# A change to a kernel

A Trainium2 kernel in raw Bass. Each change is traced through the code before it is run; then its result is given, and at the end why.

## The inputs

From the reference program:

~~~python
kernel_name = 'mk_adaln_d1_jaxref_r8_1a29f8'
~~~

The reference program's inputs, by name, type and shape:

~~~text
L0_attn_x: float32 [16, 512, 128]
L0_attn_q_w: float32 [128, 128]
L0_attn_q_b: float32 [128]
L0_attn_k_w: float32 [128, 128]
L0_attn_k_b: float32 [128]
L0_attn_v_w: float32 [128, 128]
L0_attn_v_b: float32 [128]
L0_attn_o_w: float32 [128, 128]
L0_attn_o_b: float32 [128]
L0_attn_ln1_w: float32 [128]
L0_attn_ln1_b: float32 [128]
L0_attn_ln2_w: float32 [128]
L0_attn_ln2_b: float32 [128]
L0_attn_dec_w: float32 [128, 16]
L0_attn_dec_b: float32 [16]
L0_attn_f1_w: float32 [128, 512]
L0_attn_f1_b: float32 [512]
L0_attn_f2_w: float32 [512, 128]
L0_attn_f2_b: float32 [128]
L0_ffn_ew: float32 [6, 3]
L0_ffn_act_w: float32 [6]
L0_ffn_We: float32 [20, 128, 128]
L0_ffn_be: float32 [20, 128]
L0_ffn_Wq: float32 [6, 128, 128]
L0_ffn_Wk: float32 [6, 128, 128]
L0_ffn_Wv: float32 [6, 128, 128]
L0_ffn_Wo: float32 [6, 128, 128]
L0_ffn_ln_g: float32 [128]
L0_ffn_ln_b: float32 [128]
L0_c: float32 [16, 128]
L0_wmod: float32 [128, 768]
~~~

## The kernel

This version passes the check below. Parts that the changes do not touch are left out, as marked.

~~~python
import numpy as np
import concourse.bass as bass
from concourse import mybir
from contextlib import ExitStack
FP32 = mybir.dt.float32
BF16 = mybir.dt.bfloat16
ALU = mybir.AluOpType
ACT = mybir.ActivationFunctionType
AX = mybir.AxisListType
P = 128
B, T, D = 16, 512, 128
CH = T // P
LH, LK = 16, 8
# ... lines 14 to 16 left out
LW = 2 * LK
LR = LH // 4
NODES, MAX_PREV = 6, 5
MH, DH = 8, 16
MG = MH // 4
PARTS = 6
SROWS = PARTS * DH
# ... lines 24 to 50 left out
def modulation_phase(nc, a, mod_rows):
    ctx = ExitStack()
    with ctx:
        def sb(name, shape, dt=FP32):
            return ctx.enter_context(nc.sbuf_tensor("m_" + name, shape, dt))
        def sem(name):
            return ctx.enter_context(nc.semaphore("m_" + name))
# ... lines 58 to 61 left out
        ps = ctx.enter_context(nc.psum_tensor("m_ps", [P, 2, 512], FP32))
        loaded, exp_done, dve_done, mod_summed, stored = (sem(n) for n in ("loaded", "exp_done", "dve_done", "mod_summed", "stored"))
        gates = mod[:, 2::3, :]
        block = ctx.enter_context(nc.Block())
        @block.sync
        def _(sync):
            sync.dma_start(cT[:], a["c"].rearrange("b d -> d b"), allow_slow_non_contiguous=True).then_inc(loaded, 16)
            sync.dma_start(wmod[:], a["wmod"]).then_inc(loaded, 16)
# ... lines 70 to 73 left out
        def _(ac):
            ac.wait_ge(loaded, 32)
# ... lines 76 to 83 left out
        def _(ve):
# ... lines 85 to 89 left out
            ve.tensor_tensor(silu[:], cT[:], ex[:], ALU.mult).then_inc(dve_done, 1)
# ... lines 91 to 96 left out
            ve.tensor_scalar(sign[:], gates, 0.0, 2.0, ALU.is_ge, ALU.mult).then_inc(dve_done, 1)
            ve.scalar_tensor_tensor(size[:], gates, -1.0, gates, ALU.mult, ALU.max).then_inc(dve_done, 1)
            ve.wait_ge(dve_done, 9)
            ve.tensor_scalar(size[:], size[:], 0.25, None, ALU.max).then_inc(dve_done, 1)
            ve.wait_ge(dve_done, 10)
            ve.scalar_tensor_tensor(gates, sign[:], -1.0, size[:], ALU.add, ALU.mult).then_inc(dve_done, 1)
def decay_attention_phase(nc, a, mod_rows, x_mid):
    ctx = ExitStack()
    with ctx:
        def sb(name, shape, dt=FP32):
            return ctx.enter_context(nc.sbuf_tensor("a_" + name, shape, dt))
        def sems(name):
            return [ctx.enter_context(nc.semaphore(f"a_{name}{p}")) for p in range(2)]
        ident = sb("ident", [P, P])
        upto = sb("upto", [P, P])
        after = sb("after", [P, P])
        blockmask = sb("blockmask", [P, LH, LW])
        headmask = sb("headmask", [P, LH])
# ... lines 115 to 120 stand in the diff
        rows = sb("rows", [P, 3, D])
        decb = sb("decb", [P, LH])
        f1b = sb("f1b", [P, FC])
        qw, kw, vw = sb("qw", [P, D]), sb("kw", [P, D]), sb("vw", [P, D])
        decw = sb("decw", [P, LH])
        ow = sb("ow", [P, LR, D])
        f1w = sb("f1w", [P, FFN])
        f2w = sb("f2w", [P, FC, D])
        def two(name, shape, dt=FP32):
            return [sb(f"{name}{p}", shape, dt) for p in range(2)]
        x = two("x", [P, CH, D])
        modb = two("modb", [P, 3, D])
        stats, mv = two("stats", [P, CH, 6]), two("mv", [P, CH, 2])
        var, rstd = two("var", [P, CH, 1]), two("rstd", [P, CH, 1])
        minus_half = sb("minus_half", [P, CH, 1])
        xn, h, hn, hob = (two(n, [P, CH, D]) for n in ("xn", "h", "hn", "hob"))
        xnT = two("xnT", [P, T])
        hidden = two("hidden", [P, FC, T])
        tq, rq, tk, rk = ([hidden[p][:, i, :] for p in range(2)] for i in range(4))
        phiq, phik = two("phiq", [P, T]), two("phik", [P, T])
        zb, ez, lnz, ll = (two(n, [P, CH, LH]) for n in ("zb", "ez", "lnz", "ll"))
        ll3 = two("ll3", [P, CH, 3, 32])
        llrep = two("llrep", [P, CH, LH, LK])
        vaug = two("vaug", [P, CH, LH + 1, LW])
        cum3 = two("cum3", [96, T], BF16)
        cumr = two("cumr", [96, T])
        e1t, e2t = two("e1t", [P, T]), two("e2t", [P, T])
        etok = two("etok", [P, 2, CH, LH])
        attnT = two("attnT", [P, LR, T])
        kf, kb = ([attnT[p][:, i, :].rearrange("p (c h k) -> p c h k", c=CH, h=LH) for p in range(2)] for i in range(2))
        st = two("st", [P, 6, LH, LW])
        stp = two("stp", [P, 6, LR, 4, 32])
        qf, qb = two("qf", [P, T]), two("qb", [P, T])
        qm = two("qm", [P, 2, T])
        absd, dec, at = two("absd", [P, 2, T]), two("dec", [P, 2, T]), two("at", [P, 2, T])
        un, rden = two("un", [P, T]), two("rden", [P, T])
        ps = ctx.enter_context(nc.psum_tensor("a_ps", [P, 8, T], FP32))
        def bank(p, n):
            return ps[:, 4 * p + n, :]
# ... lines 160 to 165 stand in the diff
        def norm(tag):
            return [tag + s for s in ("stats", "aggr", "eps", "out")]
        V = Steps(sems("vector_steps"), norm("ln1") + norm("ln2") + ["tq", "tk", "zb", "vaug", "ll", "ll3", "llrep",
                  "ct1", "ct2", "ct3", "ct4", "kf", "kb", "s1", "r2", "s2", "s3", "r1", "r0"]
                  + sum([([f"un{i // 4 - 1}"] if i and i % 4 == 0 else []) + [f"at{i}"] + ([f"div{(i - 6) // 4}"] if i >= 6 and i % 4 == 2 else []) for i in heads], [])
                  + [f"un{LR - 1}", f"div{LR - 1}", "x1"] + norm("ln3") + ["y"])
        S = Steps(sems("scalar_steps"), ["xnT", "rq", "rk", "eq", "ek", "ez", "lnz", "e1t", "e2t", "etok"]
                  + sum([[f"abs{i}", f"dec{i}"] for i in heads], [])
                  + ["xn2T"] + [f"gelu{m}" for m in range(FC)])
        G = Steps(sems("gpsimd_steps"), ["ln1rstd", "h1", "h", "ln2rstd", "hob", "phiq", "phik", "qf", "qb", "mask0"]
                  + [f"sp{i}" for i in range(6)]
                  + sum([[f"mask{i}"] + ([f"attn{i // 4 - 2}"] if i >= 8 and i % 4 == 0 else []) for i in heads[1:]], [])
                  + [f"attn{LR - 2}", f"attn{LR - 1}", "ln3rstd", "x1f", "gy", "xo"])
        M = Steps(sems("tensor_steps"), ["tr1", "qT", "kT", "dec", "v", "ct", "ce1", "ce2", "tok", "ktok",
                  "F01", "F2G3", "G12", "diff0", "scores0", "inter0"]
# ... lines 181 to 194 stand in the diff
            ]
            for dst, src in loads:
                sync.dma_start(dst[:], src, allow_slow_non_contiguous=True).then_inc(ld_const, 16)
            for i, n in enumerate(("ln1_w", "ln1_b", "ln2_w", "ln2_b", "q_b", "k_b")):
                sync.dma_start(cols[:, i:i + 1], a[n].rearrange("(p a) -> p a", a=1)).then_inc(ld_const, 16)
            for i, n in enumerate(("v_b", "o_b", "f2_b")):
                sync.dma_start(rows[:, i, :], a[n].rearrange("(a n) -> a n", a=1).broadcast_to([P, D])).then_inc(ld_const, 16)
            sync.dma_start(decb[:], a["dec_b"].rearrange("(a n) -> a n", a=1).broadcast_to([P, LH])).then_inc(ld_const, 16)
            for steps in (M, V, S, G):
                steps.start(sync)
            for p in range(2):
                sync.sem_inc(x_stored[p], 16)
            sync.wait_ge(pads_zero, 1)
            for g in range(4):
                src = a["o_w"].rearrange("(r g v) n -> g v r n", g=4, v=LK)[g]
                sync.dma_start(ow[32 * g:32 * g + LK, :, :], src).then_inc(ld_const, 16)
            with sync.Fori(0, B // 2) as it:
                for p in range(2):
# ... lines 213 to 215 left out
                    sync.dma_start(modb[p][:], mod_rows[bass.ds(b, 1), 0:3 * D].rearrange("a (k n) -> a k n", k=3).broadcast_to([P, 3, D])).then_inc(x_loaded[p], 16)
# ... lines 217 to 223 left out
        def _(gp):
# ... lines 225 to 229 left out
            def s_h(it, p):
                gp.wait_ge(x_loaded[p], it * 32 + 32)
                gp.wait_ge(V.sem[p], V.at("ln1out", it))
                gp.tensor_tensor(xn[p][:], xn[p][:], modb[p][:, 1:2, :].broadcast_to([P, CH, D]), ALU.mult).then_inc(G.sig(p, "h1"), 1)
                gp.wait_ge(G.sem[p], G.at("h1", it))
                gp.tensor_tensor(h[p][:], xn[p][:], modb[p][:, 0:1, :].broadcast_to([P, CH, D]), ALU.add).then_inc(G.sig(p, "h"), 1)
            def s_hob(it, p):
                inverse_root(it, p, "ln2")
                gp.tensor_tensor(hob[p][:], h[p][:], rows[:, 1:2, :].broadcast_to([P, CH, D]), ALU.add).then_inc(G.sig(p, "hob"), 1)
# ... lines 239 to 243 left out
            def s_q(it, p):
                gp.wait_ge(G.sem[p], G.at("phiq", it))
                gp.wait_ge(S.sem[p], S.at("e2t", it))
                gp.tensor_tensor(qf[p][:], phiq[p][:], e1t[p][:], ALU.mult).then_inc(G.sig(p, "qf"), 1)
                gp.tensor_tensor(qb[p][:], phiq[p][:], e2t[p][:], ALU.mult).then_inc(G.sig(p, "qb"), 1)
            def s_mask(i):
                def go(it, p):
                    if i >= 2:
                        gp.wait_ge(M.sem[p], M.at(f"scores{i - 2}", it))
                    gp.tensor_tensor(qm[p][:, i % 2, :], phiq[p][:], headmask[:, i:i + 1].broadcast_to([P, T]), ALU.mult).then_inc(G.sig(p, f"mask{i}"), 1)
                return go
            def s_states(it, p):
                for i, name in enumerate(("s1", "s2", "s3", "r0", "r1", "r2")):
                    gp.wait_ge(V.sem[p], V.at(name, it))
                    gp.tensor_tensor(stp[p][:, i].rearrange("p r g w -> p (r g) w")[:, :, 0:LW], st[p][:, i], blockmask[:], ALU.mult).then_inc(G.sig(p, f"sp{i}"), 1)
            def s_attn(r):
                def go(it, p):
                    gp.wait_ge(V.sem[p], V.at(f"div{r}", it))
                    gp.tensor_tensor(attnT[p][:, r, :], un[p][:], rden[p][:], ALU.mult).then_inc(G.sig(p, f"attn{r}"), 1)
                return go
            def s_x1f(it, p):
                inverse_root(it, p, "ln3")
                gp.tensor_tensor(hob[p][:], h[p][:], rows[:, 2:3, :].broadcast_to([P, CH, D]), ALU.add).then_inc(G.sig(p, "x1f"), 1)
            def s_out(it, p):
                gp.wait_ge(V.sem[p], V.at("y", it))
                gp.tensor_tensor(hn[p][:], hn[p][:], modb[p][:, 2:3, :].broadcast_to([P, CH, D]), ALU.mult).then_inc(G.sig(p, "gy"), 1)
                gp.wait_ge(G.sem[p], G.at("gy", it))
                gp.tensor_tensor(xn[p][:], hn[p][:], x[p][:], ALU.add).then_inc(G.sig(p, "xo"), 1)
            for p in range(2):
                gp.memset(ll3[p][:], 0.0)
                gp.memset(stp[p][:], 0.0)
                gp.memset(vaug[p][:, :, 0:LH, :], 1.0)
                gp.memset(vaug[p][:, :, LH:LH + 1, :], 0.0)
            gp.memset(minus_half[:], -0.5)
            gp.memset(ow[:], 0.0).then_inc(pads_zero, 1)
            gp.wait_ge(ld_const, N_CONST)
# ... lines 280 to 285 left out
        def _(ve):
            def norm_steps(it, p, tag, src, dst, eps):
# ... lines 288 to 298 left out
                for c in range(CH):
                    ins = ve.tensor_scalar(dst[:, c, :], src[:, c, :], mv[p][:, c, 0:1], rstd[p][:, c, :], ALU.subtract, ALU.mult)
# ... lines 301 to 308 left out
            def s_qk(it, p):
# ... lines 310 to 314 left out
                ve.tensor_tensor(zb[p][:], bank(p, 3)[:, 0:CH * LH].rearrange("p (c h) -> p c h", c=CH),
                                 decb[:].rearrange("p (a h) -> p a h", a=1).broadcast_to([P, CH, LH]), ALU.add).then_inc(V.sig(p, "zb"), 1)
                ve.wait_ge(M.sem[p], M.at("v", it))
                ve.tensor_tensor(vaug[p][:, :, 0:LH, 0:LK], bank(p, 0).rearrange("p (c h v) -> p c h v", c=CH, h=LH),
                                 rows[:, 0:1, :].rearrange("p a (h v) -> p a h v", h=LH).broadcast_to([P, CH, LH, LK]), ALU.add).then_inc(V.sig(p, "vaug"), 1)
            def s_ll(it, p):
                ve.wait_ge(S.sem[p], S.at("lnz", it))
                ve.tensor_scalar(ll[p][:], lnz[p][:], -1.0, float(np.log(LAM_MIN)), ALU.mult, ALU.max).then_inc(V.sig(p, "ll"), 1)
                ve.wait_ge(V.sem[p], V.at("ll", it))
                ve.tensor_copy(ll3[p][:, :, :, 0:LH], ll[p][:].rearrange("p c (a h) -> p c a h", a=1).broadcast_to([P, CH, 3, LH])).then_inc(V.sig(p, "ll3"), 1)
                ve.tensor_copy(llrep[p][:], ll[p][:].rearrange("p c (h a) -> p c h a", a=1).broadcast_to([P, CH, LH, LK])).then_inc(V.sig(p, "llrep"), 1)
# ... lines 326 to 335 left out
            def s_ktok(it, p):
# ... lines 337 to 339 left out
                for i, (dst, name) in enumerate(((kf[p], "kf"), (kb[p], "kb"))):
                    fade = etok[p][:, 1 - i].rearrange("p c (h a) -> p (c h) a", a=1).broadcast_to([P, CH * LH, LK])
                    ve.tensor_tensor(dst.rearrange("p c h k -> p (c h) k"), keys, fade, ALU.mult).then_inc(V.sig(p, name), 1)
            def s_states(it, p):
                def flat(ap):
                    return ap.rearrange("p h w -> p (h w)")
                half = LH * LW
# ... lines 347 to 352 left out
                ve.scalar_tensor_tensor(flat(st[p][:, 1]), flat(st[p][:, 0]), e[1], bank(p, 0)[:, half:2 * half], ALU.mult, ALU.add).then_inc(V.sig(p, "s2"), 1)
                ve.wait_ge(V.sem[p], V.at("s2", it))
                ve.scalar_tensor_tensor(flat(st[p][:, 2]), flat(st[p][:, 1]), e[2], bank(p, 1)[:, 0:half], ALU.mult, ALU.add).then_inc(V.sig(p, "s3"), 1)
                ve.wait_ge(M.sem[p], M.at("G12", it))
                ve.scalar_tensor_tensor(flat(st[p][:, 4]), flat(st[p][:, 5]), e[2], bank(p, 2)[:, half:2 * half], ALU.mult, ALU.add).then_inc(V.sig(p, "r1"), 1)
                ve.wait_ge(V.sem[p], V.at("r1", it))
                ve.scalar_tensor_tensor(flat(st[p][:, 3]), flat(st[p][:, 4]), e[1], bank(p, 2)[:, 0:half], ALU.mult, ALU.add).then_inc(V.sig(p, "r0"), 1)
            def s_at(i):
                def go(it, p):
# ... lines 362 to 365 left out
                    ve.tensor_tensor(at[p][:, i % 2, :], bank(p, 0), dec[p][:, i % 2, :], ALU.mult).then_inc(V.sig(p, f"at{i}"), 1)
                return go
            def s_un(r):
                def go(it, p):
# ... lines 370 to 373 left out
                    ve.tensor_scalar(un[p][:], bank(p, 1), floor[:], None, ALU.max).then_inc(V.sig(p, f"un{r}"), 1)
                return go
            def s_div(r):
                def go(it, p):
                    ve.wait_ge(M.sem[p], M.at(f"den{r}", it))
                    if r:
                        ve.wait_ge(G.sem[p], G.at(f"attn{r - 1}", it))
                    ve.reciprocal(rden[p][:], bank(p, 2)).then_inc(V.sig(p, f"div{r}"), 1)
                return go
            def s_x1(it, p):
                ve.wait_ge(M.sem[p], M.at("oproj", it))
                ve.wait_ge(G.sem[p], G.at("hob", it))
                ve.tensor_tensor(h[p][:], chunked(bank(p, 0)), hob[p][:], ALU.add).then_inc(V.sig(p, "x1"), 1)
                ve.wait_ge(V.sem[p], V.at("x1", it))
                norm_steps(it, p, "ln3", h[p], hn[p], 1e-5)
            def s_y(it, p):
                ve.wait_ge(M.sem[p], M.at("f2", it))
                ve.wait_ge(G.sem[p], G.at("x1f", it))
# ... lines 392 to 397 stand in the diff
                    for p in range(2):
                        stage(it, p)
        @block.scalar
        def _(ac):
            def s_xnT(it, p):
                ac.wait_ge(M.sem[p], M.at("tr1", it))
                ac.activation(xnT[p][:], bank(p, 0), ACT.Identity, bias=cols[:, 1:2], scale=cols[:, 0:1]).then_inc(S.sig(p, "xnT"), 1)
            def s_phi(it, p):
                ac.wait_ge(M.sem[p], M.at("kT", it))
                ac.wait_ge(V.sem[p], V.at("tq", it))
                ac.activation(rq[p], bank(p, 1), ACT.Relu, bias=cols[:, 4:5]).then_inc(S.sig(p, "rq"), 1)
                ac.wait_ge(V.sem[p], V.at("tk", it))
                ac.activation(rk[p], bank(p, 2), ACT.Relu, bias=cols[:, 5:6]).then_inc(S.sig(p, "rk"), 1)
                ac.activation(tq[p], tq[p], ACT.Exp).then_inc(S.sig(p, "eq"), 1)
                ac.activation(tk[p], tk[p], ACT.Exp).then_inc(S.sig(p, "ek"), 1)
# ... lines 413 to 417 left out
            def s_fades(it, p):
# ... lines 419 to 423 left out
                ac.activation(etok[p][:].rearrange("p a c h -> p (a c h)"), bank(p, 2)[:, 0:2 * CH * LH], ACT.Exp).then_inc(S.sig(p, "etok"), 1)
# ... lines 425 to 440 left out
            ac.wait_ge(ld_const, N_CONST)
# ... lines 442 to 447 left out
        def _(pe):
            def transposes(dst, src):
                for c in range(CH):
                    ins = pe.transpose(dst[:, c * P:(c + 1) * P], src[:, c * P:(c + 1) * P], ident[:])
# ... lines 452 to 456 left out
            def s_proj(it, p):
# ... lines 458 to 460 left out
                for c in range(CH):
                    ins = pe.matmul(bank(p, 3)[:, c * LH:(c + 1) * LH], xnT[p][:, c * P:(c + 1) * P], decw[:], start=True, stop=True)
# ... lines 463 to 466 left out
            def s_cum(it, p):
# ... lines 468 to 478 left out
                for n, tri in ((0, upto), (1, after)):
                    ins = pe.matmul(bank(p, 2)[:, n * CH * LH:(n + 1) * CH * LH], tri[:], ll[p][:].rearrange("p c h -> p (c h)"), start=True, stop=True)
# ... lines 481 to 485 left out
            def s_sums(it, p):
                half = LH * LW
                def one(dst, keys, c):
                    return pe.matmul(dst, keys[:, c].rearrange("p h k -> p (h k)"),
                                     vaug[p][:, c, 0:LH, :].rearrange("p h w -> p (h w)"), start=True, stop=True)
# ... lines 491 to 498 left out
            def diff_scores(it, p, i):
                pe.wait_ge(S.sem[p], S.at(f"abs{i - 1}" if i else "etok", it))
                for c in range(CH):
                    cs = slice(c * P, (c + 1) * P)
                    pe.matmul(bank(p, 3)[:, cs], pick[:, i, :], cum3[p][:, cs], start=True, stop=False, skip_group_check=True)
                    ins = pe.matmul(bank(p, 3)[:, cs], cum3[p][:, cs], unpick[:, i, :], start=False, stop=True, skip_group_check=True)
# ... lines 505 to 531 left out
            def den(it, p, r):
                pe.wait_ge(V.sem[p], V.at(f"un{r}", it))
                pe.wait_ge(V.sem[p], V.at(f"div{r - 1}" if r else "r0", it))
                pe.matmul(bank(p, 2), denrow[:], un[p][:], start=True, stop=True).then_inc(M.sig(p, f"den{r}"), 1)
# ... lines 536 to 548 left out
            def s_last(it, p):
                intra(it, p, LH - 1)
# ... lines 551 to 555 left out
                    for r in rounds:
                        ins = pe.matmul(bank(p, 0)[:, c * D:(c + 1) * D], attnT[p][:, r, c * P:(c + 1) * P], ow[:, r, :],
                                        start=(r == 0), stop=(r == LR - 1))
                ins.then_inc(M.sig(p, "oproj"), 1)
            def s_tr2(it, p):
                pe.wait_ge(V.sem[p], V.at("ln3out", it))
                transposes(bank(p, 1), hn[p][:].rearrange("p c n -> p (c n)")).then_inc(M.sig(p, "tr2"), 1)
            def s_f1(it, p):
                pe.wait_ge(S.sem[p], S.at("xn2T", it))
                for m in range(FC):
                    pe.matmul(bank(p, (2 + m) % 4), f1w[:, m * P:(m + 1) * P], xnT[p][:], start=True, stop=True).then_inc(M.sig(p, f"f1_{m}"), 1)
            def s_f2(it, p):
                pe.wait_ge(S.sem[p], S.at(f"gelu{FC - 1}", it))
                for c in range(CH):
                    for m in range(FC):
                        ins = pe.matmul(bank(p, 2)[:, c * D:(c + 1) * D], hidden[p][:, m, c * P:(c + 1) * P], f2w[:, m, :],
# ... lines 572 to 577 stand in the diff
                    for p in range(2):
                        stage(it, p)
class Count:
    def __init__(self, sem, events, slots, by=1):
        self.sem, self.events, self.slots, self.by = sem, events, slots, by
    def start(self, eng):
        eng.sem_inc(self.sem, self.by)
    def at(self, it, s, k=0):
        if s < 0:
            return it * (self.slots * self.events * self.by) + self.by
        return it * (self.slots * self.events * self.by) + (s * self.events + k + 2) * self.by
def chain_weights(nc, a, w):
    ctx = ExitStack()
    with ctx:
        def sb(name, shape, dt=FP32):
            return ctx.enter_context(nc.sbuf_tensor("w_" + name, shape, dt))
        ident = sb("ident", [P, P])
# ... lines 595 to 603 left out
        ps = ctx.enter_context(nc.psum_tensor("w_ps", [P, 8, 512], FP32))
        loaded = ctx.enter_context(nc.semaphore("w_loaded"))
        sem = [[ctx.enter_context(nc.semaphore("w_" + n))] for n in ("tensor_steps", "vector_steps")]
        M = Steps(sem[0], ["turned", "joined", "biases", "bo"])
        V = Steps(sem[1], ["ordered", "turned", "joined", "biases", "wo", "bo"])
        block = ctx.enter_context(nc.Block())
        n_loads = [0]
        @block.sync
        def _(sync):
            def load(dst, src):
                n_loads[0] += 16
                sync.dma_start(dst, src, allow_slow_non_contiguous=True).then_inc(loaded, 16)
            load(ident[:], a["c_ident"])
            load(beT[:], a["be"].rearrange("e d -> d e"))
            load(ew[:], a["ew"].rearrange("(x c) k -> x c k", x=1).broadcast_to([P, NODES, 3]))
            load(aw[:], a["act_w"].rearrange("(x c) -> x c", x=1).broadcast_to([P, NODES]))
# ... lines 620 to 629 left out
            sync.wait_ge(loaded, n_loads[0])
        ALL = 16 * (8 + 3 * NODES)
        @block.tensor
        def _(pe):
            pe.wait_ge(loaded, ALL)
            for k in range(2):
                for c in range(NODES):
                    n = k * NODES + c
                    ins = pe.transpose(ps[:, n // 4, (n % 4) * P:(n % 4 + 1) * P], edge[:, k, c, :], ident[:])
# ... lines 639 to 656 left out
        def _(ve):
            ve.wait_ge(loaded, ALL)
            for c in range(NODES):
                for dst, src in ((w["wq"], edge_q), (wkd, wkv[:, 0])):
                    ins = ve.tensor_copy(dst[:, c, :].rearrange("p (d h) -> p d h", h=MH), src[:, c, :].rearrange("p (h d) -> p d h", h=MH))
# ... lines 662 to 665 left out
            for k in range(2):
                for c in range(NODES):
                    n = k * NODES + c
                    ins = ve.tensor_scalar((w["wk"], w["wv"])[k][:, c, :], ps[:, 3 + n // 4, (n % 4) * P:(n % 4 + 1) * P],
                                           ew[:, c, 1 + k:2 + k], None, ALU.mult)
            ins.then_inc(V.sig(0, "joined"), 1)
            ve.wait_ge(M.sem[0], M.at("biases", 0))
            ve.tensor_tensor(w["bk"][:], ps[:, 6, 0:NODES], ew[:, :, 1], ALU.mult)
            for c, (edges, _) in enumerate(WIRING):
                ve.tensor_scalar(w["bq"][:, c:c + 1], beT[:, edges[0]:edges[0] + 1], ew[:, c, 0:1], None, ALU.mult)
                ve.tensor_copy(w["eq"][:, c:c + 1], ew[:, c, 0:1])
            ve.tensor_tensor(bv[:], ps[:, 6, NODES:2 * NODES], ew[:, :, 2], ALU.mult).then_inc(V.sig(0, "biases"), 1)
            for c in range(NODES):
                ins = ve.tensor_scalar(w["wo"][:, c, :], wo[:, c, :], aw[:, c:c + 1], None, ALU.mult)
# ... lines 680 to 685 left out
RING = 4
PRING = 3
SCALE = DH ** -0.5
def node_chain_phase(nc, a, w, mod_rows, x_mid, out):
    ctx = ExitStack()
    with ctx:
        def sb(name, shape, dt=FP32):
            return ctx.enter_context(nc.sbuf_tensor("b_" + name, shape, dt))
        counts = []
        def count(name, events, slots=SLOTS, by=1):
            counts.append(Count(ctx.enter_context(nc.semaphore("b_" + name)), events, slots, by))
            return counts[-1]
        ident, identb = sb("ident", [P, P]), sb("identb", [P, P], BF16)
# ... lines 699 to 702 left out
        node = [[sb(f"node{n}_{i}", [P, T]) for i in range(5)] for n in range(LANES)]
        stats, mv, var, rstd = sb("stats", [P, CH, 6]), sb("mv", [P, CH, 2]), sb("var", [P, CH, 1]), sb("rstd", [P, CH, 1])
        hx = [sb(f"hx{n}", [P, CH, D]) for n in range(2)]
        qf, kf, rest = sb("qf", [P, T]), sb("kf", [P, T]), sb("rest", [P, T])
        qp, kp = ([sb(f"{n}{i}", [P, 3, T], BF16) for i in range(2)] for n in ("qp", "kp"))
        qst, kst = ([sb(f"{n}{i}", [SROWS + 2, MH, T], BF16) for i in range(RING)] for n in ("qst", "kst"))
        vaug = [sb(f"vaug{i}", [P, CH, MH, 2 * DH]) for i in range(RING)]
        mx = [sb(f"mx{i}", [P, MH, CH]) for i in range(2)]
        nm = [sb(f"nm{g}", [P, CH, 2, 4], BF16) for g in range(MG)]
        nrow = [sb(f"nrow{g}", [8, T], BF16) for g in range(MG)]
        prob = [sb(f"prob{i}", [P, 4, T]) for i in range(PRING)]
        ctxu = [sb(f"ctxu{g}", [P, T]) for g in range(MG)]
        rden = sb("rden", [P, CH, 4, 1])
        ctxn, ctxT = sb("ctxn", [P, CH, D]), sb("ctxT", [P, T])
        ps = ctx.enter_context(nc.psum_tensor("b_ps", [P, 8, T], FP32))
        s1_bank = [ps[:, n, :] for n in range(2)]
# ... lines 719 to 724 stand in the diff
        h_rstd, h_scaled, h_ready, h_turned, n0_ready = (count(n, 1, LANES) for n in
                                                         ("h_rstd", "h_scaled", "h_ready", "h_turned", "n0_ready"))
        o_turned, o_stats, o_aggr, o_eps, o_norm = (count(n, 1, LANES) for n in ("o_turned", "o_stats", "o_aggr", "o_eps", "o_norm"))
        o_rstd, o_gain, o_scaled, o_ready = (count(n, e, LANES) for n, e in (("o_rstd", 1), ("o_gain", 1), ("o_scaled", 2), ("o_ready", 1)))
        k_raw, q_raw, qq_raw, v_raw = (count(n, 1) for n in ("k_raw", "q_raw", "qq_raw", "v_raw"))
        k_ready, q_ready, qq_ready, v_ready = (count(n, 1) for n in ("k_ready", "q_ready", "qq_ready", "v_ready"))
        k_split, q_split = count("k_split", 4), count("q_split", 4)
        k_stacked, q_stacked = ([count(f"{n}{i}", PARTS, SLOTS // 2, 16) for i in range(2)] for n in ("k_stacked", "q_stacked"))
        s1_done, max_done = count("s1_done", MH * CH), count("max_done", MH * CH)
        max_split, max_turned, max_row = count("max_split", 2 * MG), count("max_turned", MG), count("max_row", MG)
        max_stacked = [count(f"max_stacked{g}", 1, by=16) for g in range(MG)]
        UNITS = MG * CH
# ... lines 737 to 743 stand in the diff
        def tile(s, n):
            return node[lane(s)][TILE[n]]
        def valid(s):
            return 0 <= s < SLOTS
        def last_node(s):
            return valid(s) and s >= SLOTS - LANES
        TIMES = range(-3, SLOTS + 1)
        def wait_node(eng, it, s, n):
            if n < 0:
                eng.wait_ge(n0_ready.sem, n0_ready.at(it, lane(s)))
            else:
                eng.wait_ge(node_ready.sem, node_ready.at(it, n * LANES + lane(s)))
# ... lines 756 to 766 stand in the diff
                sync.wait_ge(split.sem, split.at(it, s, 3))
                for i, part in enumerate(order):
                    src = parts[s % 2][:, part, :]
                    sync.dma_start(dst[s % RING][i * DH:(i + 1) * DH], src).then_inc(done[s % 2].sem, 16)
            def store_max(it, s, g):
                sync.wait_ge(max_row.sem, max_row.at(it, s, g))
                for_h = qst[s % RING][SROWS:SROWS + 2, 4 * g:4 * g + 4, :]
                sync.dma_start(for_h, nrow[g][:]).then_inc(max_stacked[g].sem, 16)
            with sync.Fori(0, B // LANES) as it:
                for n in range(LANES):
                    b = sync.snap(it * LANES + n)
                    sync.wait_ge(stored[n].sem, stored[n].at(it, -1))
                    sync.dma_start(xm[n][:], x_mid[bass.ds(b, 1)].rearrange("a (c p) n -> (a p) c n", p=P)).then_inc(x_in[n].sem, 16)
                    sync.dma_start(modb[n][:], mod_rows[bass.ds(b, 1), 3 * D:6 * D].rearrange("a (k n) -> a k n", k=3).broadcast_to([P, 3, D])).then_inc(x_in[n].sem, 16)
                for t in TIMES:
                    if valid(t):
                        store_max(it, t, 1)
                    if valid(t + 2):
                        stack(it, t + 2, kp, K_PART, k_split, kst, k_stacked)
                        stack(it, t + 2, qp, Q_PART, q_split, qst, q_stacked)
                    if valid(t + 1):
                        store_max(it, t + 1, 0)
                    if last_node(t - 1):
                        s = t - 1
                        n = lane(s)
                        b = sync.snap(it * LANES + n)
                        sync.wait_ge(o_ready.sem, o_ready.at(it, n))
                        sync.dma_start(out[bass.ds(b, 1)].rearrange("a (c p) n -> (a p) c n", p=P), hx[n % 2][:]).then_inc(stored[n].sem, 16)
            for n in range(LANES):
                sync.wait_ge(stored[n].sem, stored[n].at(B // LANES, -1))
        @block.gpsimd
        def _(gp):
            gp.memset(minus_half[:], -0.5)
            for i in range(RING):
                gp.memset(vaug[i][:], 1.0)
# ... lines 802 to 807 stand in the diff
                gp.tensor_tensor(rstd[:], var[:], minus_half[:], ALU.pow).then_inc(h_rstd.sem, 1)
                gp.wait_ge(h_out.sem, h_out.at(it, n))
                gp.tensor_tensor(hx[n % 2][:], hx[n % 2][:], modb[n][:, 1:2, :].broadcast_to(rows), ALU.mult).then_inc(h_scaled.sem, 1)
                gp.wait_ge(h_scaled.sem, h_scaled.at(it, n))
                gp.tensor_tensor(hx[n % 2][:], hx[n % 2][:], modb[n][:, 0:1, :].broadcast_to(rows), ALU.add).then_inc(h_ready.sem, 1)
            def split(it, s, ready, whole, parts, stacked, done, before):
                gp.wait_ge(ready.sem, ready.at(it, s))
                gp.wait_ge(stacked[s % 2].sem, stacked[s % 2].at(it, (s - 2) // 2, PARTS - 1))
                p = parts[s % 2]
                z = zero[:].broadcast_to([P, T])
                gp.tensor_tensor(p[:, 0, :], whole[:], z, ALU.add).then_inc(done.sem, 1)
                gp.wait_ge(done.sem, done.at(it, s, 0))
                gp.wait_ge(before[0].sem, before[0].at(it, before[1], 3))
                gp.tensor_tensor(rest[:], whole[:], p[:, 0, :], ALU.subtract).then_inc(done.sem, 1)
                gp.wait_ge(done.sem, done.at(it, s, 1))
                gp.tensor_tensor(p[:, 1, :], rest[:], z, ALU.add).then_inc(done.sem, 1)
                gp.wait_ge(done.sem, done.at(it, s, 2))
                gp.wait_ge(s2_done.sem, s2_done.at(it, s - RING, 2 * UNITS - 1))
                gp.tensor_tensor(p[:, 2, :], rest[:], p[:, 1, :], ALU.subtract).then_inc(done.sem, 1)
            def output(it, s):
# ... lines 828 to 830 left out
                gp.tensor_tensor(modb[n][:, 0:1, :], modb[n][:, 2:3, :], gain[:], ALU.mult)
                gp.tensor_tensor(modb[n][:, 1:2, :], modb[n][:, 2:3, :], shift[:], ALU.mult).then_inc(o_gain.sem, 1)
                gp.wait_ge(o_gain.sem, o_gain.at(it, n))
                gp.tensor_tensor(xm[n][:], xm[n][:], modb[n][:, 1:2, :].broadcast_to(rows), ALU.add).then_inc(o_scaled.sem, 1)
                gp.wait_ge(o_norm.sem, o_norm.at(it, n))
                gp.tensor_tensor(hx[n % 2][:], hx[n % 2][:], modb[n][:, 0:1, :].broadcast_to(rows), ALU.mult).then_inc(o_scaled.sem, 1)
                gp.wait_ge(o_scaled.sem, o_scaled.at(it, n, 1))
                gp.tensor_tensor(hx[n % 2][:], hx[n % 2][:], xm[n][:], ALU.add).then_inc(o_ready.sem, 1)
            with gp.Fori(0, B // LANES) as it:
                for n in range(LANES):
                    input_norm(it, n)
                for t in TIMES:
                    if valid(t + 3):
                        split(it, t + 3, k_ready, kf, kp, k_stacked, k_split, (q_split, t + 2))
                        split(it, t + 3, qq_ready, qf, qp, q_stacked, q_split, (k_split, t + 3))
                    if last_node(t - 1):
# ... lines 847 to 852 stand in the diff
                for c in range(CH):
                    ins = ve.bn_stats(stats[:, c, :], src[:, c, :])
                ins.then_inc(stats_c.sem, 1)
                ve.wait_ge(stats_c.sem, stats_c.at(it, n))
                ve.memset(spare[:], 0.0)
                for c in range(CH):
                    ins = ve.bn_aggr(mv[:, c, :], stats[:, c, :])
                ins.then_inc(aggr_c.sem, 1)
                ve.wait_ge(aggr_c.sem, aggr_c.at(it, n))
                ve.tensor_scalar(var[:], mv[:, :, 1:2], eps, None, ALU.add).then_inc(eps_c.sem, 1)
                ve.wait_ge(rstd_c.sem, rstd_c.at(it, n))
                for c in range(CH):
                    ins = ve.tensor_scalar(dst[:, c, :], src[:, c, :], mv[:, c, 0:1], rstd[:, c, :], ALU.subtract, ALU.mult)
                ins.then_inc(out_c.sem, 1)
            def input_norm(it, n):
                ve.wait_ge(x_in[n].sem, x_in[n].at(it, 0))
# ... lines 869 to 875 left out
            def split_max(it, s, g):
# ... lines 877 to 879 left out
                ve.tensor_scalar(nm[g][:, :, 0, :], m, -1.0, None, ALU.mult).then_inc(max_split.sem, 1)
                ve.wait_ge(max_split.sem, max_split.at(it, s, 2 * g))
                ve.scalar_tensor_tensor(nm[g][:, :, 1, :], m, -1.0, nm[g][:, :, 0, :], ALU.mult, ALU.subtract).then_inc(max_split.sem, 1)
            def normalise(it, s, g):
# ... lines 884 to 889 left out
                ve.tensor_tensor(ctxn[:, :, 64 * g:64 * g + 64].rearrange("p c (h d) -> p c h d", h=4),
                                 misc.rearrange("p (c h w) -> p c h w", c=CH, h=4)[:, :, :, 0:DH],
                                 rden[:].broadcast_to([P, CH, 4, DH]), ALU.mult).then_inc(ctx_norm.sem, 1)
# ... lines 893 to 897 left out
            def values(it, s):
                ve.wait_ge(v_raw.sem, v_raw.at(it, s))
                ve.wait_ge(pv_done.sem, pv_done.at(it, s - RING, UNITS - 1))
                ve.tensor_copy(vaug[s % RING][:, :, :, 0:DH], misc.rearrange("p (c h d) -> p c h d", c=CH, h=MH)).then_inc(v_ready.sem, 1)
# ... lines 902 to 929 left out
        def _(ac):
            ac.wait_ge(loaded, N_CONST)
# ... lines 932 to 954 left out
            def max_rows(it, s, g):
                ac.wait_ge(max_turned.sem, max_turned.at(it, s, g))
                ac.wait_ge(max_stacked[g].sem, max_stacked[g].at(it, s - 1))
                ac.activation(nrow[g][:], misc.bitcast(BF16)[0:8, 0:T], ACT.Copy).then_inc(max_row.sem, 1)
# ... lines 959 to 974 left out
                            context(it, t - 1, 1)
                        if hs == 1 and valid(t + 3):
                            keys(it, t + 3)
                        if hs == 2 and valid(t):
                            max_rows(it, t, 1)
                        if hs == 6 and valid(t - 1):
                            context_back(it, t - 1)
                        if hs == 9 and valid(t):
                            context(it, t, 0)
                        if hs == 9 and valid(t + 1):
                            max_rows(it, t + 1, 0)
                        if hs == 10 and valid(t + 3):
                            node_queries(it, t + 3)
                        if hs == 12 and valid(t + 3):
                            head_queries(it, t + 3)
# ... lines 990 to 996 stand in the diff
                    c, s0, k0 = free[0]
                    pe.wait_ge(c.sem, c.at(it, s0, k0))
                free[0] = (reader, s, k)
            def transposes(src):
                for c in range(CH):
                    ins = pe.transpose(misc[:, c * P:(c + 1) * P], src[:, c * P:(c + 1) * P], ident[:])
                return ins
            def first_node(it, n):
                shared(it, n0_ready, n)
                pe.wait_ge(h_ready.sem, h_ready.at(it, n))
                transposes(hx[n % 2][:].rearrange("p c n -> p (c n)")).then_inc(h_turned.sem, 1)
            def scores_by_query(it, s, hs):
                h = hs // 2
                for k in (2 * hs, 2 * hs + 1):
                    if k == 0:
                        pe.wait_ge(k_stacked[s % 2].sem, k_stacked[s % 2].at(it, s // 2, PARTS - 1))
                        pe.wait_ge(q_stacked[s % 2].sem, q_stacked[s % 2].at(it, s // 2, PARTS - 1))
                    m = s * MH * CH + k - 2
                    pe.wait_ge(max_done.sem, max_done.at(it, m // (MH * CH) if m >= 0 else -1, m % (MH * CH)))
                    c = k % CH
                    pe.matmul(s1_bank[k % 2], qst[s % RING][0:SROWS, h, c * P:(c + 1) * P], kst[s % RING][0:SROWS, h, :],
                              start=True, stop=True).then_inc(s1_done.sem, 1)
            def scores_by_key(it, s, hs):
# ... lines 1020 to 1025 left out
                for j in range(2):
                    h = 4 * g + 2 * (hs % 2) + j
                    ins = pe.matmul(s2_bank[hs % 2][:, j, :], kst[s % RING][:, h, c * P:(c + 1) * P], qst[s % RING][:, h, :],
                                    start=True, stop=True)
                ins.then_inc(s2_done.sem, 1)
            def weigh_values(it, s, u):
# ... lines 1032 to 1039 left out
                for j in range(4):
                    ins = pe.matmul(ctx_bank[32 * j:32 * j + 32, :], vaug[s % RING][:, c, 4 * g + j, :], prob[(UNITS * s + u) % PRING][:, j, :],
                                    start=(c == 0), stop=(c == CH - 1))
                ins.then_inc(pv_done.sem, 1)
            def turn_max(it, s, g):
                shared(it, max_row, s, g)
                pe.wait_ge(max_split.sem, max_split.at(it, s, 2 * g + 1))
                for c in range(CH):
                    ins = pe.transpose(misc.bitcast(BF16)[0:8, c * P:(c + 1) * P], nm[g][:, c].rearrange("p a h -> p (a h)"), identb[:])
# ... lines 1049 to 1124 left out
                            turn_context(it, t, 0)
                        if hs == 14 and valid(t + 3):
                            values(it, t + 3)
def build(nc, a, out):
    mod_rows = nc.dram_tensor("mod_rows", (B, 6 * D), FP32, kind="Internal").ap()
    x_mid = nc.dram_tensor("x_mid", (B, T, D), FP32, kind="Internal").ap()
    modulation_phase(nc, a, mod_rows)
    decay_attention_phase(nc, a, mod_rows, x_mid)
    ctx = ExitStack()
    with ctx:
        w = {n: ctx.enter_context(nc.sbuf_tensor("chain_" + n, [P, NODES, D], FP32)) for n in ("wqe", "wq", "wk", "wv", "wo")}
        w |= {n: ctx.enter_context(nc.sbuf_tensor("chain_" + n, [P, NODES], FP32)) for n in ("bq", "bk", "bo", "eq")}
        chain_weights(nc, a, w)
        node_chain_phase(nc, a, w, mod_rows, x_mid, out)
_ATTN = ["x", "q_w", "q_b", "k_w", "k_b", "v_w", "v_b", "o_w", "o_b", "ln1_w", "ln1_b", "ln2_w", "ln2_b",
# ... lines 1140 to 1163 stand in the diff
    from concourse.bass_utils import run_bass_kernel_spmd
    nc = bacc.Bacc("TRN2", target_bir_lowering=False, num_devices=1)
    given = {n: inputs["L0_attn_" + n] for n in _ATTN}
    given |= {n: inputs["L0_ffn_" + n] for n in _CHAIN}
    given |= {"c": inputs["L0_c"], "wmod": inputs["L0_wmod"]}
    given |= constants()
    arrays, aps = {}, {}
    for name, value in given.items():
        arrays[f"in_{name}"] = v = np.ascontiguousarray(value)
        aps[name] = nc.dram_tensor(f"in_{name}", v.shape, mybir.dt.from_np(v.dtype), kind="ExternalInput").ap()
    out = nc.dram_tensor("out", (B, T, D), FP32, kind="ExternalOutput").ap()
    build(nc, aps, out)
    r = run_bass_kernel_spmd(nc, [arrays], core_ids=[0])
    return r.results[0]["out"]
~~~

## The check

Each version is built for the chip and then run in the instruction-level simulator with its race detector on. The run must end, and the outputs must be finite and agree with the reference within bounds. A version can fail by a data race, a semaphore race, a deadlock, NaN or inf, wrong values, a read of memory that it has not written, or a refusal by the build. The simulator fills memory that was never written with NaN and refuses most reads of bytes that still belong to an earlier tile.

## Change 1, to the kernel above

~~~diff
--- before.py
+++ after.py
@@ -115,6 +115,7 @@
         pick = sb("pick", [96, LH, P], BF16)
         unpick = sb("unpick", [96, LH, P], BF16)
         spare = sb("spare", [P, 1])
+        pick1 = sb("pick1", [96, LH])
         denrow = sb("denrow", [P, P])
         floor = sb("floor", [P, 1])
         cols = sb("cols", [P, 6])
@@ -160,6 +161,7 @@
         def chunked(ap):
             return ap.rearrange("p (c n) -> p c n", c=CH)
         ld_const = ctx.enter_context(nc.semaphore("a_const_loaded"))
+        picks_ready = ctx.enter_context(nc.semaphore("a_picks_ready"))
         pads_zero = ctx.enter_context(nc.semaphore("a_pads_zero"))
         x_loaded, x_stored = sems("x_loaded"), sems("x_stored")
         heads, rounds = range(LH), range(LR)
@@ -181,14 +183,14 @@
                   + sum([[f"diff{i}", f"scores{i}", f"intra{i - 1}"] + ([f"inter{i // 4}"] if i % 4 == 0 else [])
                          + ([f"den{(i - 6) // 4}"] if i >= 6 and i % 4 == 2 else []) for i in heads[1:]], [])
                   + [f"intra{LH - 1}", f"den{LR - 1}", "oproj", "tr2"] + [f"f1_{m}" for m in range(FC)] + ["f2"])
-        N_CONST = 16 * (16 + 6 + 3 + 1 + 4)
+        N_CONST = 16 * (15 + 6 + 3 + 1 + 4)
         block = ctx.enter_context(nc.Block())
         @block.sync
         def _(sync):
             loads = [
                 (ident, a["c_ident"]), (upto, a["c_upto"]), (after, a["c_after"]),
-                (blockmask, a["c_blockmask"]), (headmask, a["c_headmask"]), (pick, a["c_pick"]),
-                (unpick, a["c_unpick"]), (denrow, a["c_denrow_a"]), (floor, a["c_floor"]),
+                (blockmask, a["c_blockmask"]), (headmask, a["c_headmask"]), (pick1, a["c_pick"]),
+                (denrow, a["c_denrow_a"]), (floor, a["c_floor"]),
                 (qw, a["q_w"]), (kw, a["k_w"]), (vw, a["v_w"]), (decw, a["dec_w"]), (f1w, a["f1_w"]),
                 (f2w, a["f2_w"].rearrange("(m p) n -> p m n", p=P)),
                 (f1b, a["f1_b"].rearrange("(m p) -> p m", p=P)),
@@ -392,6 +394,10 @@
                 ve.tensor_tensor(hn[p][:], chunked(bank(p, 2)), hob[p][:], ALU.add).then_inc(V.sig(p, "y"), 1)
             ve.wait_ge(ld_const, N_CONST)
             ve.wait_ge(pads_zero, 1)
+            spread = pick1[:].rearrange("p (h a) -> p h a", a=1).broadcast_to([96, LH, P])
+            ve.tensor_copy(pick[:], spread).then_inc(picks_ready, 1)
+            ve.wait_ge(picks_ready, 1)
+            ve.tensor_scalar(unpick[:], pick[:], -1.0, None, ALU.mult).then_inc(picks_ready, 1)
             attn = sum([([s_un(i // 4 - 1)] if i and i % 4 == 0 else []) + [s_at(i)] + ([s_div((i - 6) // 4)] if i >= 6 and i % 4 == 2 else []) for i in heads], [])
             with ve.Fori(0, B // 2) as it:
                 for stage in [s_ln1, s_ln2, s_qk, s_ll, s_cum, s_ktok, s_states] + attn + [s_un(LR - 1), s_div(LR - 1), s_x1, s_y]:
@@ -572,6 +578,7 @@
                                         start=(m == 0), stop=(m == FC - 1))
                 ins.then_inc(M.sig(p, "f2"), 1)
             pe.wait_ge(ld_const, N_CONST)
+            pe.wait_ge(picks_ready, 2)
             with pe.Fori(0, B // 2) as it:
                 for stage in ([s_tr1, s_proj, s_cum, s_ktok, s_sums, s_first] + [s_head(i) for i in heads[1:]]
                               + [s_last, s_lastden, s_oproj, s_tr2, s_f1, s_f2]):
@@ -719,6 +726,7 @@
         s2_bank = [ps[:, 2 + 2 * n:4 + 2 * n, :] for n in range(2)]
         ctx_bank, misc = ps[:, 6, :], ps[:, 7, :]
         loaded = ctx.enter_context(nc.semaphore("b_const_loaded"))
+        ones_ready = ctx.enter_context(nc.semaphore("b_ones_ready"))
         filled = ctx.enter_context(nc.semaphore("b_filled"))
         x_in, stored = ([count(f"{n}{i}", 1, 1, by) for i in range(LANES)] for n, by in (("x_in", 32), ("stored", 16)))
         h_stats, h_aggr, h_eps, h_out = (count(n, 1, LANES) for n in ("h_stats", "h_aggr", "h_eps", "h_out"))
@@ -737,7 +745,7 @@
         s2_done, exp_done, pv_done = count("s2_done", 2 * UNITS), count("exp_done", 2 * UNITS), count("pv_done", UNITS)
         ctx_out, ctx_turned, den_inv, ctx_norm = (count(n, MG) for n in ("ctx_out", "ctx_turned", "den_inv", "ctx_norm"))
         ctx_back, ctxT_ready, o_raw, node_ready = (count(n, 1) for n in ("ctx_back", "ctxT_ready", "o_raw", "node_ready"))
-        N_CONST = 16 * (4 + RING)
+        N_CONST = 16 * 3
         block = ctx.enter_context(nc.Block())
         def lane(s):
             return s % LANES
@@ -756,11 +764,8 @@
         @block.sync
         def _(sync):
             sync.dma_start(ident[:], a["c_ident"]).then_inc(loaded, 16)
-            sync.dma_start(identb[:], a["c_identb"]).then_inc(loaded, 16)
             sync.dma_start(gain[:, 0, :], a["ln_g"].rearrange("(a n) -> a n", a=1).broadcast_to([P, D])).then_inc(loaded, 16)
             sync.dma_start(shift[:, 0, :], a["ln_b"].rearrange("(a n) -> a n", a=1).broadcast_to([P, D])).then_inc(loaded, 16)
-            for i in range(RING):
-                sync.dma_start(kst[i][SROWS:SROWS + 2].rearrange("p h n -> p (h n)"), a["c_onesb"]).then_inc(loaded, 16)
             for c in counts:
                 c.start(sync)
             def stack(it, s, parts, order, split, dst, done):
@@ -802,6 +807,7 @@
             gp.memset(zero[:], 0.0).then_inc(filled, 1)
             gp.wait_ge(filled, 1)
             gp.wait_ge(loaded, N_CONST)
+            gp.tensor_copy(identb[:], ident[:]).then_inc(filled, 1)
             rows = [P, CH, D]
             def input_norm(it, n):
                 gp.wait_ge(h_eps.sem, h_eps.at(it, n))
@@ -847,6 +853,9 @@
                         output(it, t - 1)
         @block.vector
         def _(ve):
+            for i in range(RING):
+                ins = ve.memset(kst[i][SROWS:SROWS + 2], 1.0)
+            ins.then_inc(ones_ready, 1)
             ve.wait_ge(loaded, N_CONST)
             ve.wait_ge(filled, 1)
             def norm(it, n, src, dst, eps, stats_c, aggr_c, eps_c, rstd_c, out_c):
@@ -990,7 +999,8 @@
         @block.tensor
         def _(pe):
             pe.wait_ge(loaded, N_CONST)
-            pe.wait_ge(filled, 1)
+            pe.wait_ge(filled, 2)
+            pe.wait_ge(ones_ready, 1)
             free = [None]
             def shared(it, reader, s, k=0):
                 if free[0]:
@@ -1140,24 +1150,16 @@
          "dec_w", "dec_b", "f1_w", "f1_b", "f2_w", "f2_b"]
 _CHAIN = ["ew", "act_w", "We", "be", "Wq", "Wk", "Wv", "Wo", "ln_g", "ln_b"]
 def constants():
-    import ml_dtypes
     p = np.arange(P)
     c = {"c_ident": np.eye(P), "c_upto": p[:, None] <= p[None, :], "c_after": p[:, None] > p[None, :],
          "c_headmask": p[:, None] // LK == np.arange(LH)}
     c["c_blockmask"] = np.repeat(c["c_headmask"][:, :, None], LW, 2)
-    pick = np.zeros((96, LH, P))
-    for part in range(3):
-        for h in range(LH):
-            pick[32 * part + h, h, :] = 1
+    c["c_pick"] = np.arange(96)[:, None] % 32 == np.arange(LH)
     same = p[:, None] // 32 == p[None, :] // 32
     c["c_denrow_a"] = same & (p[:, None] % 32 == LK)
     c["c_denrow_b"] = same & (p[:, None] % 32 == DH)
     c["c_floor"] = np.where(p % 32 // LK == 1, LION_EPS, np.finfo(np.float32).min)[:, None]
     c = {k: np.ascontiguousarray(v, dtype=np.float32) for k, v in c.items()}
-    c["c_pick"] = pick.astype(ml_dtypes.bfloat16)
-    c["c_unpick"] = (-pick).astype(ml_dtypes.bfloat16)
-    c["c_identb"] = np.eye(P).astype(ml_dtypes.bfloat16)
-    c["c_onesb"] = np.ones((2, MH * T)).astype(ml_dtypes.bfloat16)
     return c
 def kernel(**inputs):
     import concourse.bacc as bacc
~~~

### Trace

1. Hunks in order.
 - `pick1 = sb("pick1", [96, LH])`: new FP32 SBUF buffer, 64 bytes per partition.
 - `picks_ready`: new semaphore in the attention phase.
 - `N_CONST` goes from 16 + 14 loads to 15 + 14. The `pick` and `unpick` loads go, and `(pick1, a["c_pick"])` comes.
 - Vector prologue: a broadcast copy into `pick`, a wait, a multiply into `unpick`.
 - Tensor prologue: `pe.wait_ge(picks_ready, 2)`.
 - `ones_ready`: new semaphore in the chain phase.
 - Chain `N_CONST` goes from 16 * 8 to 16 * 3.
 - The loads of `identb` and of four `kst` tails go.
 - GpSimd: `identb` copied from `ident`, with a second increment of `filled`.
 - Vector: four memsets of `kst[i][96:98]`.
 - Tensor: waits `filled` 2 and `ones_ready` 1.
 - `constants()`: `c_pick` becomes [96, 16] FP32; `c_unpick`, `c_identb` and `c_onesb` go.

2. Does `pick1` fit? With FC = 4 and FFN = 512 (inferred, since those lines are left out), the attention phase adds up as follows.
 - Single buffers: 20720 before the change, plus 16 for `minus_half`.
 - Each parity: 94112, so 188224 for both.
 - Total: 208960 before, 209024 after.
 - That leaves about 3,800, so 64 more bytes fit.

3. Does the load count match? The list now holds `ident`, `upto`, `after`, `blockmask`, `headmask`, `pick1`, `denrow`, `floor` (8), `qw`, `kw`, `vw`, `decw`, `f1w` (13), `f2w`, `f1b` (15). Then come 6 columns, 3 rows, 1 `decb` and 4 `ow`. That makes 29 transfers, 464 in the semaphore, and `16 * (15 + 6 + 3 + 1 + 4)` = 464. A wait at the full sum can pass only when every transfer has landed, since each contributes its whole 16.

4. Does the new constant carry the old values? `np.arange(96)[:, None] % 32 == np.arange(LH)` is true at row 32*part + h, column h, for parts 0 to 2. Row 0 gives h = 0, row 47 gives h = 15, row 48 gives 16 and matches nothing, row 95 gives 31 and matches nothing. The old loop set `pick[32 * part + h, h, :] = 1`, the same set. The entry stands before the float32 conversion line, so the boolean becomes FP32 and the DMA into FP32 `pick1` needs no cast. That matters because a sync-issued DMA cannot cast. Shapes [96, 16] agree on both sides.

5. Vector operands. `spread` views `pick1` as [96, 16, 1] broadcast to [96, 16, 128]. The output `pick` is [96, 16, 128] BF16. Partitions come from dim 0 on both sides, starting at 0. The same broadcast form is used for `decb`. The values 0, 1 and -1 are exact in BF16, and the second instruction gives -0 for zeros, as `-pick` did on the host.

6. Is the read of `pick` by the second vector instruction ordered? Issue order on the vector engine does not make a same-engine read safe: the Trainium skill's VectorE page says the drain is not a visibility fence. The code has `then_inc(picks_ready, 1)` and then `ve.wait_ge(picks_ready, 1)`, so the multiply starts after the copy is complete. The wait can be met only by the copy, because the multiply's increment comes after it. The first read of `pick1` sits behind `ve.wait_ge(ld_const, N_CONST)`.

7. Who reads `pick` and `unpick`? In the printed lines, the matmuls of `diff_scores`, on tensor, behind `pe.wait_ge(picks_ready, 2)`. Value 2 needs both increments. They are written once before `Fori` and never again, so trips 0, 4 and 7 read constant data. Is there a cycle? Vector waits for `ld_const` and `pads_zero`. Those need sync and GpSimd, and GpSimd's `pads_zero` increment precedes its own load wait. Nothing there needs tensor.

8. Chain loads. The remaining sync increments of `loaded` are `ident`, `gain` and `shift`: 48 = 16 * 3. The old eight were those three, `identb` and four tails, which agrees with 4 + RING. Did the removed transfers carry another wait? They only counted into `loaded`. What depended on them is `identb` in `turn_max` and the `kst` tails in `scores_by_key`.

9. `identb`. GpSimd runs `gp.memset(zero[:], 0.0).then_inc(filled, 1)`, waits for 1, waits for `loaded` 48, then copies `ident` (FP32 [P, P]) into `identb` (BF16 [P, P]) and makes `filled` 2. Both operands are SBUF, so GpSimd may touch them, and each core copies its own partitions. The read of `ident` is behind the load wait. The printed tensor reader is behind `pe.wait_ge(filled, 2)`. Could `filled` be ambiguous? Vector's wait for 1 is met by the memset's increment, and the second increment follows GpSimd's own wait for 1. So value 1 always means the memset, and 2 means both.

10. `kst` tails. `kst[i]` is [98, 8, 512] BF16, so `[96:98]` starts at partition 96, a quadrant boundary, and spans 2 partitions and 4096 elements. An SBUF memset of BF16 is legal, and 1.0 is exact. Is a 0:96 row overwritten? No: the stacking DMA writes `dst[s % RING][i * DH:(i + 1) * DH]`, with i at most 5, hence rows 0 to 95. The bytes are disjoint from the memset.

11. Does one increment cover four memsets? `ins` is the memset of `kst[3]`. The first three have no increment. The Trainium skill's PSUM page calls the vector queue strict FIFO, and all four run on that one engine, so the last one's completion stands behind the others. `norm` signals likewise: `ins.then_inc(stats_c.sem, 1)` after four `bn_stats`. All four rings are written, so slots 0 to 3 and every later reuse find ones. `scores_by_query` reads only `[0:SROWS]`.

12. Are the memsets too early? They run before any wait in the block, as GpSimd's `vaug` memsets do. The bytes may have held weight-phase buffers. That phase is its own `nc.Block`, and its sync ends with `sync.wait_ge(loaded, n_loads[0])`, so no load into them is outstanding. Whether a block's end joins the engines is not printed, but the memsets ask for nothing that the removed unguarded sync loads into the same rows did not.

13. Deadlock in the chain prologue: vector signals `ones_ready` before any wait, GpSimd needs only `loaded`, and tensor waits on both. There is no cycle. The dropped names `c_unpick`, `c_identb` and `c_onesb` have no remaining printed user, and `ml_dtypes` was used only for them.

14. Weighing. No step ended in a fault. The riskiest new access is tensor's read of the `kst` tails that vector wrote, closed by `pe.wait_ge(ones_ready, 1)`. Next is the read of `unpick`, closed by `pe.wait_ge(picks_ready, 2)`. The counts 464 and 48 match the transfers, and the values are unchanged. The forecast is that this version will pass. The remaining doubt lies in left-out lines and in the thin SBUF margin.

Verdict before the run: it passes the check (chance of passing: 93 in 100).

### Result

The version passed the check.

## Why change 1 passed

A near version failed with a data race:

~~~text
RaceCondition: Serialization hazard (Pool instruction with Q7 core 6 writing SBUF partitions 96-111 then Pool instruction with Q7 core 0 writing SBUF partitions 96-111): the earlier instruction is Pool instruction #648 and engine Pool is only synchronized with Pool instructions through #646 when the current instruction issues; two Q7 cores both reading, or both writing, the same 16 SBUF partitions at the same time can corrupt data and hang the Pool engine (seen on trn2 hardware). Make the Pool engine wait for the earlier instruction's completion before it issues the current one.
Earlier instruction:
[cut]
~~~

From that version to this one:

~~~diff
--- before.py
+++ after.py
@@ -727,4 +727,5 @@
         ctx_bank, misc = ps[:, 6, :], ps[:, 7, :]
         loaded = ctx.enter_context(nc.semaphore("b_const_loaded"))
+        ones_ready = ctx.enter_context(nc.semaphore("b_ones_ready"))
         filled = ctx.enter_context(nc.semaphore("b_filled"))
         x_in, stored = ([count(f"{n}{i}", 1, 1, by) for i in range(LANES)] for n, by in (("x_in", 32), ("stored", 16)))
@@ -804,5 +805,4 @@
             for i in range(RING):
                 gp.memset(vaug[i][:], 1.0)
-                gp.memset(kst[i][SROWS:SROWS + 2], 1.0)
             gp.memset(zero[:], 0.0).then_inc(filled, 1)
             gp.wait_ge(filled, 1)
@@ -854,4 +854,7 @@
         @block.vector
         def _(ve):
+            for i in range(RING):
+                ins = ve.memset(kst[i][SROWS:SROWS + 2], 1.0)
+            ins.then_inc(ones_ready, 1)
             ve.wait_ge(loaded, N_CONST)
             ve.wait_ge(filled, 1)
@@ -998,4 +1001,5 @@
             pe.wait_ge(loaded, N_CONST)
             pe.wait_ge(filled, 2)
+            pe.wait_ge(ones_ready, 1)
             free = [None]
             def shared(it, reader, s, k=0):
~~~

The place most easily broken is the filling of `kst[i][SROWS:SROWS + 2]`, partitions 96 and 97. In the near version GpSimd did it: `gp.memset(kst[i][SROWS:SROWS + 2], 1.0)` directly after `gp.memset(vaug[i][:], 1.0)`, with no wait between. `vaug[i]` starts at partition 0, so its partitions 96-111 belong to Q7 core 6. The `kst` slice starts at 96, and cores are counted from the operand's start, so its rows belong to core 0.

The message reports exactly core 6 writing 96-111, then core 0 writing 96-111, with Pool synchronized only through #646 while the earlier instruction is #648. The pair is likely a `vaug[i]` memset and the `kst[i]` memset after it. The deciding rule, two cores not writing the same 16 partitions unordered, comes from the message. The Trainium skill's GPSIMD page adds that consecutive Pool instructions are no barrier between cores.

Here the fill is `ve.memset(kst[i][SROWS:SROWS + 2], 1.0)` on the vector engine, with `ins.then_inc(ones_ready, 1)` and `pe.wait_ge(ones_ready, 1)` ahead of tensor's reads. The `vaug` memsets stay on GpSimd; the printed Pool prologue now holds full-partition operands from 0, so each core meets only its own rows.

The trace in hindsight. Steps 10 and 11 decided it: the tails are written by the vector engine and one increment after the fourth memset covers them. No step asked which Q7 core writes which partitions, the fault the near version met; step 9's "each core copies its own partitions" touches it only for `identb`.

Step 13 has one false sentence. "`ml_dtypes` was used only for them": the old `c_pick` line used it too, so four entries. "GpSimd needs only `loaded`" holds for what other engines must signal; it leaves out `gp.wait_ge(filled, 1)`, which GpSimd's own memset meets.

Step 2 rested on inferred FC and FFN, and step 12 on an unprinted block end. The pass settles that the build accepts the space and that the simulator's detector found no race there; nothing ran on a chip.

To carry over. When an initialisation of a partition slice such as 96-97 replaces a DMA, check which engine issues it: on GpSimd, cores count from the slice's start, so a neighbouring unsynchronized Pool write from partition 0 puts a different core on the same 16 partitions.
